# A change to a kernel

A Trainium2 kernel in Tile. Each change is traced through the code before it is run; then its result is given, and at the end why.

## The inputs

From the reference program:

~~~python
kernel_name = 'mk_adaln_attn_ffn_d2_seqx_r4_682ef0'
~~~

The reference program's inputs, by name, type and shape:

~~~text
x: float32 [2, 1024, 256]
cond_8: float32 [2, 8]
L0_cond_weight: float32 [8, 256, 256]
L0_cond_mask: float32 [256, 256]
L0_cond_bias: float32 [256]
L0_attn_wq: float32 [2, 256, 128]
L0_attn_wk: float32 [2, 256, 128]
L0_attn_wv: float32 [2, 256, 128]
L0_attn_wo: float32 [256, 256]
L0_cond2_W_up: float32 [8, 512, 256]
L0_cond2_b_up: float32 [8, 512]
L0_cond2_W_gate: float32 [8, 512, 256]
L0_cond2_b_gate: float32 [8, 512]
L0_cond2_W_down: float32 [8, 256, 512]
L0_cond2_b_down: float32 [8, 256]
L0_ffn_Wg: float32 [8, 256]
L0_ffn_W1: float32 [8, 256, 1024]
L0_ffn_W2: float32 [8, 512, 256]
L1_cond_skill_gate: float32 [8, 256, 1024]
L1_cond_skill_up: float32 [8, 256, 1024]
L1_cond_skill_down: float32 [8, 1024, 256]
L1_cond_shared_gate: float32 [256, 1024]
L1_cond_shared_up: float32 [256, 1024]
L1_cond_shared_down: float32 [1024, 256]
L1_attn_Wg: float32 [256, 256]
L1_attn_bg: float32 [256]
L1_attn_Wc: float32 [256, 256]
L1_attn_bc: float32 [256]
L1_cond2_W_base: float32 [256, 256]
L1_cond2_b_base: float32 [256]
L1_cond2_As: float32 [8, 16, 256]
L1_cond2_Bs: float32 [8, 256, 16]
L1_ffn_W1: float32 [1024, 256]
L1_ffn_b1: float32 [1024]
L1_ffn_W2: float32 [256, 1024]
L1_ffn_b2: float32 [256]
~~~

## The kernel

This version passes the check below. Parts that the changes do not touch are left out, as marked.

~~~python
from contextlib import ExitStack
import numpy as np
import concourse.bass as bass
import concourse.tile as tile
from concourse import mybir
from concourse.masks import make_identity
F32 = mybir.dt.float32
F16 = mybir.dt.float16
BF = mybir.dt.bfloat16
U32 = mybir.dt.uint32
AF = mybir.ActivationFunctionType
ALU = mybir.AluOpType
AX = mybir.AxisListType
PSUM = bass.MemoryType.PSUM
DRAM = bass.MemoryType.DRAM
P = 128
NT = 2048
TC = 4
CW = 512
E = 8
CAP = 640
NSC = 9216
def body(tc, A, out, dbg=None):
    nc = tc.nc
    act, dve, pool, pe = nc.scalar, nc.vector, nc.gpsimd, nc.tensor
    def opn(name, **kw):
        es = ExitStack()
        return es, es.enter_context(tc.tile_pool(name=name, bufs=1, reuse_waits="tile", **kw))
# ... lines 29 to 31 left out
    dp = s_dp.enter_context(tc.tile_pool(name="dp", bufs=1, space=DRAM))
    s_pt, pt = opn("pt", space=PSUM)
    s_ps, pss = opn("pss", space=PSUM)
    s_b0, lb0 = opn("lb0", side="left")
    s_b1, lb1 = opn("lb1", side="left")
# ... lines 37 to 39 left out
    def dump(name, ap):
        if dbg is not None and name in dbg:
            nc.sync.dma_start(dbg[name], ap)
    PT = [pt, 3]
    def psum(name, shape=(P, CW), dt=F32):
        return PT[0].tile(list(shape), dt, tag="t", name=name, bufs=PT[1])
    def mm3(ps, terms, start=True, stop=True):
        n = len(terms)
        for i, (wh, wl, ah, al) in enumerate(terms):
            pe.matmul(ps, lhsT=wh, rhs=ah, start=start and i == 0, stop=False)
            pe.matmul(ps, lhsT=wl, rhs=ah, start=False, stop=False)
        for i, (wh, wl, ah, al) in enumerate(terms):
            pe.matmul(ps, lhsT=wh, rhs=al, start=False, stop=stop and i == n - 1)
    def raw_tile(name):
        return wp.tile([P, 1024], F32, tag="raw", name=name, bufs=4)
    def pair_tile(p, tag, name, bufs):
        return p.tile([P, 2, 2, CW], F16, tag=tag, name=name, bufs=bufs)
    def split_w(hi, lo, src, scale, eng=None):
        if eng is pool:
            pool.tensor_scalar_mul(src, src, scale)
            act.copy(hi, src)
            pool.tensor_tensor(lo, src, hi, ALU.subtract)
            return
        act.activation(hi, src, AF.Copy, scale=scale)
        dve.scalar_tensor_tensor(lo, src, scale, hi, ALU.mult, ALU.subtract)
    def split_ps(dst, m, ps, bias=None, scale=1.0, cols=slice(0, CW)):
        hi, lo = dst[:, m, 0, cols], dst[:, m, 1, cols]
        if bias is not None:
            act.activation(hi, ps, AF.Identity, bias=bias)
            dve.scalar_tensor_tensor(lo, ps, bias, hi, ALU.add, ALU.subtract)
        else:
            act.activation(hi, ps, AF.Copy, scale=scale)
            dve.scalar_tensor_tensor(lo, ps, scale, hi, ALU.mult, ALU.subtract)
    def split_sb(dst, m, src, eng=None, cols=slice(0, CW)):
        act.copy(dst[:, m, 0, cols], src)
        (eng or dve).tensor_tensor(dst[:, m, 1, cols], src, dst[:, m, 0, cols], ALU.subtract)
    fl = lambda a: a.rearrange("p k o -> p (k o)")
    condbc = cp.tile([P, 2, E], F32, name="condbc")
    nc.sync.dma_start(fl(condbc), A["cond"].rearrange("b g -> (b g)").partition_broadcast(P))
    xres = []
    for t in range(TC):
        x_t = cp.tile([P, 2, CW], F32, name=f"xres{t}")
        xres.append(x_t)
    wraw = []
    for g2 in range(4):
        r = raw_tile(f"wc{g2}")
        for i in range(2):
            nc.sync.dma_start(
                r[:, i * 512:(i + 1) * 512], A["wc"][:, g2 * 1024 + i * 512:g2 * 1024 + (i + 1) * 512])
        wraw.append(r)
    qr0 = la1.tile([P, 1024], F32, tag="pf", name="qr0", bufs=2)
    qr1 = la1.tile([P, 1024], F32, tag="pf", name="qr1", bufs=2)
# ... lines 92 to 94 left out
    pb = cp.tile([P, 18], F32, name="pb")
# ... lines 96 to 98 left out
    rope = la2.tile([P, 3, 8, 32], F32, name="rope")
# ... lines 100 to 102 left out
    ident = cp.tile([P, P], F32, name="ident")
    make_identity(nc, ident)
    identb = cp.tile([P, P], BF, name="identb")
    pool.tensor_copy(identb, ident)
    cmask = cp.tile([P, P], BF, name="cmask")
    pool.memset(cmask, 0.0)
    pool.affine_select(out=cmask, in_=cmask, pattern=[[-1, P]], compare_op=ALU.is_ge,
                       fill=-1e30, base=0, channel_multiplier=1)
    tri = cp.tile([P, P], BF, name="tri")
    pool.memset(tri, 1.0)
    pool.affine_select(out=tri, in_=tri, pattern=[[1, P]], compare_op=ALU.is_gt,
                       fill=0.0, base=0, channel_multiplier=-1)
    c64 = cp.tile([64, P], F16, name="c64")
    pool.memset(c64, 64.0)
    onesb = cp.tile([P, P], BF, name="onesb")
    pool.memset(onesb, 1.0)
    zero = cp.tile([P, 256], F16, name="zero")
    pool.memset(zero, 0.0)
    xe = dp.tile([NSC, 512], F16, name="xe")
    eo = dp.tile([E * CAP, 256], F32, name="eo")
    zrow = xe[0:E * CAP].rearrange("(e p n) (g f) -> e p (n g) f", e=E, p=P, g=2)
    def zero_init(e):
        nc.sync.dma_start(zrow[e], zero.unsqueeze(1).to_broadcast([P, 2 * CAP // P, 256]))
    wb = []
    wt0 = la1.tile([P, 1024], F32, tag="ph", name="wt0", bufs=3)
    wt1 = la1.tile([P, 1024], F32, tag="ph", name="wt1", bufs=3)
    def w_bot(b):
        h = la2.tile([P, 2, 256], F16, name=f"wbh{b}")
        l = la2.tile([P, 2, 256], F16, name=f"wbl{b}")
        for k in range(2):
            acc = wt0[:, b * 512 + k * 256:b * 512 + (k + 1) * 256]
            for g in range(E):
                src = wraw[g // 2][:, (g % 2) * 512 + k * 256:(g % 2) * 512 + (k + 1) * 256]
                y = condbc[:, b, g:g + 1]
                if b == 0 and (k == 0 or g > 4):
                    if g == 0:
                        dve.tensor_scalar(acc, src, y, None, ALU.mult)
                    else:
                        dve.scalar_tensor_tensor(acc, src, y, acc, ALU.mult, ALU.add)
                elif g == 0:
                    act.activation(acc, src, AF.Copy, scale=y)
                else:
                    tmp = wt1[:, (g % 4) * 256:(g % 4 + 1) * 256]
                    act.activation(tmp, src, AF.Copy, scale=y)
                    pool.tensor_tensor(acc, acc, tmp, ALU.add)
        for k in range(2):
            acc = wt0[:, b * 512 + k * 256:b * 512 + (k + 1) * 256]
            dve.scalar_tensor_tensor(acc, acc, 32.0, qr0[:, k * 256:(k + 1) * 256], ALU.mult, ALU.mult)
            act.copy(h[:, k], acc)
            dve.tensor_tensor(l[:, k], acc, h[:, k], ALU.subtract)
        wb.append((h, l))
    w_bot(0)
    bs = cp.tile([P, 18], F32, name="bs")
    act.mul(bs[:, 0:2], pb[:, 0:2], 32.0)
    act.mul(bs[:, 2:4], pb[:, 2:4], 0.5)
    act.mul(bs[:, 6:8], pb[:, 6:8], 64.0)
    wqh = la2.tile([P, 2, 768], F16, name="wqh")
    wql = la2.tile([P, 2, 768], F16, name="wql")
    split_w(wqh[:, 0, 0:512], wql[:, 0, 0:512], qr0[:, 512:1024], 16.0)
    split_w(wqh[:, 0, 512:768], wql[:, 0, 512:768], qr1[:, 0:256], 16.0)
    split_w(wqh[:, 1], wql[:, 1], qr1[:, 256:1024], 16.0)
    QK, VS, OS, PO, MX, LT = {}, {}, {}, {}, {}, [None]
    x1s = [None] * TC
    SQ = (0,3)
    LQ = []
    def qkv(t):
        b, j = t // 2, t % 2
        if j == 0:
            QK[b] = la1.tile([P, 4, 2, 1024], F16, tag="qk", name=f"qk{b}", bufs=2)
            VS[b] = la1.tile([P, 8, 2, 256], F16, tag="vs", name=f"vs{b}", bufs=2)
        xs = pair_tile(la2, "x0", f"x0s{t}", 1)
        for m in range(2):
            split_sb(xs, m, xres[t][:, m], dve if t == 0 else pool)
        hs = pair_tile(la2, "hs", f"hs{t}", 2)
        for mo in range(2):
            ps = psum(f"pc{t}{mo}")
            osl = slice(mo * P, (mo + 1) * P)
            h, l = wb[b]
            mm3(ps, [(h[:, k, osl], l[:, k, osl], xs[:, k, 0], xs[:, k, 1]) for k in range(2)])
            split_ps(hs, mo, ps, bias=bs[:, mo:mo + 1])
        dump(f"hs{t}", hs)
        vs = VS[b]
        for tb in range(4):
            kc = 4 * j + tb
            tsl = slice(tb * P, (tb + 1) * P)
            hp_ = [(hs[:, k, 0, tsl], hs[:, k, 1, tsl]) for k in range(2)]
            big = pss.tile([P, 1024], F32, tag="s", name=f"pa{t}{tb}", bufs=2) if t in SQ and tb % 2 else None
            ps = psum(f"pq{t}{tb}") if big is None else big[:, 0:CW]
            mm3(ps, [(*hp_[k], wqh[:, k, 0:512], wql[:, k, 0:512]) for k in range(2)])
            pv = ps.rearrange("p (h d) -> p h d", h=4)
            pr = pv[:, :, 0:64].rearrange("p h (e i) -> p h e i", e=2)
            ra = la2.tile([P, 4, 2, 32], F32, tag="ra", name="ra", bufs=2)
            rb = la2.tile([P, 4, 2, 32], F32, tag="rb", name="rb", bufs=2)
            cs_ = rope[:, 0, kc].unsqueeze(1).unsqueeze(1).to_broadcast([P, 4, 2, 32])
            sn_ = rope[:, 1:3, kc].unsqueeze(1).to_broadcast([P, 4, 2, 32])
            dve.tensor_tensor(ra, pr, cs_, ALU.mult)
            dve.tensor_tensor(rb, pr[:, :, ::-1, :], sn_, ALU.mult)
            lp_ = pool.tensor_tensor(ra, ra, rb, ALU.add)
            qh = la2.tile([P, 4, 2, P], F16, tag="qh", name="qh", bufs=2)
            rv = ra.rearrange("p h e i -> p h (e i)")
            act.copy(qh[:, :, 0, 0:64], rv)
            pool.tensor_tensor(qh[:, :, 1, 0:64], rv, qh[:, :, 0, 0:64], ALU.subtract)
            act.activation(qh[:, :, 0, 64:128], pv[:, :, 64:128], AF.Copy, scale=1.0 / 64)
            dve.scalar_tensor_tensor(qh[:, :, 1, 64:128], pv[:, :, 64:128], 1.0 / 64, qh[:, :, 0, 64:128], ALU.mult, ALU.subtract)
            tr = nc.sync.dma_start_transpose(QK[b].rearrange("p a l t -> p (a l) t")[:, :, kc * P:(kc + 1) * P],
                                        qh.rearrange("p h l d -> p (h l d)"))
            LT[0] = tr = tr.ins
            if t < 2:
                with tc.issue_after(tr):
                    zero_init(4 * t + tb)
            ps = psum(f"pv{t}{tb}", (P, 256)) if big is None else big[:, CW:CW + 256]
            mm3(ps, [(*hp_[k], wqh[:, k, 512:768], wql[:, k, 512:768]) for k in range(2)])
            LQ[:] = [lp_.ins, act.activation(vs[:, kc, 0], ps, AF.Copy, scale=1.0 / 64).ins]
            dve.scalar_tensor_tensor(vs[:, kc, 1], ps, 1.0 / 64, vs[:, kc, 0], ALU.mult, ALU.subtract)
    SC = 1.0 / (64.0 * 128.0)
    LN256 = 5.545177444479562
    def att_scores(b, qt, heads):
        nk = (qt + 1) * P
        nh = len(heads)
        qsl = slice(qt * P, (qt + 1) * P)
        s = pss.tile([P, 1024], F32, tag="s", name=f"s{b}{qt}{heads[0]}", bufs=2)
        for i, hd in enumerate(heads):
            qs, ks = QK[b][:, hd], QK[b][:, 2 + hd]
            for c0 in range(0, nk, CW):
                c1 = min(nk, c0 + CW)
# ... lines 228 to 234 left out
        if heads[0] == 0:
            MX[b, qt] = la1.tile([P, 4, 2], F32, tag="mx", name=f"mx{b}{qt}", bufs=4)
        mx = MX[b, qt]
        h0 = heads[0]
        if nh == 2:
            dve.tensor_reduce(mx[:, 0], s.rearrange("p (h n) -> p h n", h=2)[:, :, 0:nk], AX.X, ALU.max)
        else:
            dve.tensor_reduce(mx[:, 0, h0:h0 + 1], s[:, 0:nk], AX.X, ALU.max)
        dve.tensor_scalar(mx[:, 1, h0:h0 + nh], mx[:, 0, h0:h0 + nh], -SC, LN256, ALU.mult, ALU.add)
        pf = la1.tile([P, 1024], F32, tag="pf", name="pf", bufs=2)
        ph = la1.tile([P, 2048], F16, tag="ph", name="ph", bufs=3)
        phv = ph[:, 0:nh * 2 * nk].rearrange("p (h l n) -> p h l n", h=nh, l=2)
        pfv = pf[:, 0:nh * nk].rearrange("p (h n) -> p h n", h=nh)
        for i, hd in enumerate(heads):
            act.activation(pfv[:, i], s[:, i * CW:i * CW + nk], AF.Exp, bias=mx[:, 1, hd:hd + 1], scale=SC,
                           accum_out=mx[:, 2, hd:hd + 1])
        act.copy(phv[:, :, 0], pfv)
        half = 0 if nh * nk < 512 else (nk * 5 // 8 // 32 * 32 if nh == 1 else nk // 2)
        if half:
            dve.tensor_tensor(phv[:, :, 1, 0:half], pfv[:, :, 0:half], phv[:, :, 0, 0:half], ALU.subtract)
        pool.tensor_tensor(phv[:, :, 1, half:nk], pfv[:, :, half:nk], phv[:, :, 0, half:nk], ALU.subtract)
        pT = la1.tile([P, 16, P], F16, tag="pT", name="pT", bufs=3)
        nc.sync.dma_start_transpose(pT[:, 0:nh * 2 * (qt + 1)], ph[:, 0:nh * 2 * nk])
        return pT
    def att_out(b, qt, heads, pT):
        vs = VS[b]
        if (b, qt // 4) not in OS:
            OS[b, qt // 4] = pair_tile(la1, "os", f"os{b}{qt // 4}", 2)
        if heads[0] == 0:
            PO[b, qt] = pss.tile([P, 2, P], F32, tag="o", name=f"po{b}{qt}", bufs=1)
        po = PO[b, qt]
        n = qt + 1
        for i, hd in enumerate(heads):
            vsl = slice(hd * P, (hd + 1) * P)
            o = i * 2 * n
            mm3(po[:, hd], [(pT[:, o + kc], pT[:, o + n + kc], vs[:, kc, 0, vsl], vs[:, kc, 1, vsl]) for kc in range(n)])
        if heads[-1] == 1:
            mx = MX[b, qt]
            dve.reciprocal(mx[:, 3], mx[:, 2])
            on = la1.tile([P, 2, P], F32, tag="on", name=f"on{b}{qt}", bufs=1)
            oq = la1.tile([P, 2, 2, P], F16, tag="oq", name=f"oq{b}{qt}", bufs=2)
# ... lines 276 to 280 left out
    def att_proj(b, j, cols):
        t = 2 * b + j
        os_ = OS[b, j]
        if x1s[t] is None:
            x1s[t] = pair_tile(lb[b], "x1", f"x1s{t}", 2)
        for mo in range(2):
            ps = pss.tile([P, CW], F32, tag="o", name=f"pw{t}{mo}{cols.start}", bufs=1)[:, cols]
            osl = slice(mo * P, (mo + 1) * P)
            mm3(ps, [(woh[:, k, osl], wol[:, k, osl], os_[:, k, 0, cols], os_[:, k, 1, cols]) for k in range(2)])
            xr = xres[t][:, mo, cols]
            dve.scalar_tensor_tensor(xr, ps, 1.0 / 128, xr, ALU.mult, ALU.add)
            split_sb(x1s[t], mo, xr, cols=cols)
        if cols.stop == CW:
            dump(f"x1_{t}", xres[t])
    def attention(b, order, lag=2):
# ... lines 296 to 298 left out
        pts = {}
        for i in range(len(seq) + lag):
            if i < len(seq):
                pts[i] = att_scores(b, *seq[i])
            if i >= lag:
                qt, heads = seq[i - lag]
                att_out(b, qt, heads, pts.pop(i - lag))
                if heads[-1] == 1:
                    j, r4 = qt // 4, qt % 4
                    if (b, j) == (1, 1):
                        if r4 % 2:
                            att_proj(b, j, slice((r4 - 1) * P, (r4 + 1) * P))
                    elif r4 == 3:
                        att_proj(b, j, slice(0, CW))
    qkv(0)
    lq0 = LQ[:]
    w_bot(1)
    qkv(1)
    r = raw_tile("rwo")
    woh = la1.tile([P, 2, 256], F16, name="woh")
    wol = la1.tile([P, 2, 256], F16, name="wol")
    with tc.issue_after(LT[0]):
        nc.sync.dma_start(r[:, 0:512], A["wo"])
    split_w(fl(woh), fl(wol), r[:, 0:512], 16.0)
    lt1 = LT[0]
    attention(0, range(8))
    qkv(2)
    qkv(3)
    s_a2.close()
    s_c2, hp = opn("hp", side="left")
    WgT = cp.tile([P, 2, E], F32, name="WgT")
    nc.sync.dma_start(WgT, A["WgT"])
    iota8 = cp.tile([P, E], F32, name="iota8")
    nc.sync.dma_start(iota8, A["iota8"].partition_broadcast(P))
    trash = cp.tile([P, 2, 16], F32, name="trash")
    nc.sync.dma_start(trash, A["trash"])
    gidx = cp.tile([P, 2, 16], U32, name="gidx")
    gates = cp.tile([P, 2, 16], F32, name="gates")
    cum = cp.tile([P, 17, E], BF, name="cum")
    dve.memset(cum[:, 0], 0.0)
    scat = []
    c2w = {}
    CE = (dve,pool)
    def c2_weights(b):
        lp = lb[b]
        r = nc.sync.value_load(cix[0:1, b, 0:1], min_val=0, max_val=7)
        bpk = lp.tile([P, 266], F32, name=f"bpk{b}")
        nc.sync.dma_start(bpk, A["bpk"][bass.ds(r, 1)].rearrange("o p f -> p (o f)"))
        wsp = lp.tile([P, 4096], F16, name=f"c2w{b}")
        wdn_hi = lp.tile([P, 4, 264], F16, name=f"wdnh{b}")
        wdn_lo = lp.tile([P, 4, 264], F16, name=f"wdnl{b}")
        for c in range(4):
            rw = raw_tile(f"c2r{b}{c}")
            nc.sync.dma_start(rw, A["c2"][bass.ds(r, 1), :, c * 1024:(c + 1) * 1024].rearrange("o p f -> p (o f)"))
            if c < 2:
                split_w(wsp[:, c * 2048:c * 2048 + 1024], wsp[:, c * 2048 + 1024:(c + 1) * 2048], rw, 64.0, CE[b])
            elif c == 2:
                split_w(wdn_hi[:, :, 0:256], wdn_lo[:, :, 0:256], rw.rearrange("p (k o) -> p k o", k=4), 64.0, CE[b])
            else:
                pm = psum(f"pm{b}", (P, 4, E))
                for hc in range(4):
                    for k in range(2):
                        pe.matmul(pm[:, hc], lhsT=rw[:, k * 512 + hc * P:k * 512 + (hc + 1) * P], rhs=WgT[:, k],
                                  start=k == 0, stop=k == 1)
                split_w(wdn_hi[:, :, 256:264], wdn_lo[:, :, 256:264], pm, 64.0)
        bdx = raw_tile(f"bdx{b}")
        brow = bdx[:, 512:776]
        dve.tensor_scalar_mul(brow[:, 0:256], bpk[:, 10:266], 64.0)
        bdk = bdx[:, 0:256].rearrange("p (k m) -> p k m", k=2)
        dve.tensor_copy(bdk, bpk[:, 8:10].unsqueeze(2).to_broadcast([P, 2, P]))
        pl = psum(f"pl{b}", (P, E))
        for k in range(2):
            pe.matmul(pl, lhsT=bdk[:, k], rhs=WgT[:, k], start=k == 0, stop=k == 1)
        dve.tensor_scalar_mul(brow[:, 256:264], pl, 64.0)
        bw = lp.tile([64, 264], F16, name=f"bw{b}")
        dve.memset(bw, 0.0)
        act.copy(bw[0:1], brow[0:1])
        act.copy(bw[32:33], brow[32:33])
        dve.tensor_tensor(bw[32:33], brow[32:33], bw[32:33], ALU.subtract)
        bx = lp.tile([P, 12], F32, name=f"bx{b}")
        dve.tensor_scalar_mul(bx[:, 0:8], bpk[:, 0:8], 64.0)
        dve.tensor_scalar_mul(bx[:, 8:12], bpk[:, 0:4], 0.5)
        c2w[b] = (wsp, wdn_hi, wdn_lo, bw, bx)
    def route(t, b0, nb, zt, lg, ps):
        jb = 4 * t + b0
        jsl = slice(jb, jb + nb)
        rp = (hp, hp, cp)[t] if t < 3 else lw
        lm = rp.tile([P, nb, E], F32, tag=f"lm{max(t, 1)}", name=f"lm{jb}", bufs=2)
        li = hp.tile([P, nb, E], U32, tag="li", name="li", bufs=2)
        for i in range(nb):
            dve.max(lm[:, i], lg[b0 + i])
            dve.max_index(li[:, i], lm[:, i], lg[b0 + i])
        lf = rp.tile([P, 2, nb], F32, tag=f"lf{max(t, 1)}", name=f"lf{jb}", bufs=2)
        dve.tensor_copy(lf, li[:, :, 0:2].rearrange("p t k -> p k t"))
        oh = hp.tile([P, 2, nb, E], F32, tag="oh", name="oh", bufs=2)
        dve.tensor_tensor(oh, iota8.unsqueeze(1).unsqueeze(1).to_broadcast([P, 2, nb, E]),
                          lf.unsqueeze(3).to_broadcast([P, 2, nb, E]), ALU.is_equal)
        sel = hp.tile([P, nb, E], BF, tag="sel", name="sel", bufs=2)
        dve.tensor_tensor(sel, oh[:, 0], oh[:, 1], ALU.add)
        pp = ps[:, 264:264 + nb * E].rearrange("p (t e) -> p t e", e=E)
        pe.matmul(pp, lhsT=onesb, rhs=cum[:, jb].unsqueeze(1).to_broadcast([P, nb, E]), start=True, stop=False)
        pe.matmul(pp, lhsT=tri, rhs=sel, start=False, stop=nb == 1)
        for i in range(nb - 1):
            pe.matmul(pp[:, i + 1:nb], lhsT=onesb, rhs=sel[:, i].unsqueeze(1).to_broadcast([P, nb - 1 - i, E]),
                      start=False, stop=i == nb - 2)
        for i in range(nb):
            dve.tensor_tensor(cum[:, jb + i + 1], cum[:, jb + i], sel[:, i], ALU.add)
        base = hp.tile([P, 2, nb], F32, tag="base", name="base", bufs=2)
        dve.tensor_scalar_mul(base, lf, float(CAP))
        dve.tensor_tensor(oh, oh, pp.unsqueeze(1).to_broadcast([P, 2, nb, E]), ALU.mult)
        pos = rp.tile([P, 2, nb], F32, tag=f"pos{max(t, 1)}", name=f"pos{jb}", bufs=2)
        dve.tensor_reduce(pos, oh, AX.X, ALU.add)
        ia = hp.tile([P, 2, nb], F32, tag="ia", name="ia", bufs=2)
        ib = hp.tile([P, 2, nb], F32, tag="ib", name="ib", bufs=2)
        dve.scalar_tensor_tensor(ib, pos, float(CAP) - 0.5, trash[:, :, jsl], ALU.is_gt, ALU.mult)
        dve.scalar_tensor_tensor(ia, pos, float(CAP), base, ALU.min, ALU.add)
        sidx = rp.tile([P, 2, nb], U32, tag=f"sidx{max(t, 1)}", name=f"sidx{jb}", bufs=2)
        RT[:] = [dve.tensor_tensor(sidx, ia, ib, ALU.max).ins]
        for i in range(nb):
            for k in range(2):
                ins = pool.indirect_dma_start(out=xe, out_offset=bass.IndirectOffsetOnAxis(ap=sidx[:, k, i:i + 1], axis=0),
                                              in_=zt[b0 + i].rearrange("p a d -> p (a d)"), in_offset=None)
                for q in scat:
                    tc.declare_no_dep(ins.ins, q.ins, reason="disjoint rows")
                scat.append(ins)
        def rest():
            rq = hp if t < 2 else lw
            keep = rq.tile([P, 2, nb], F32, tag=f"keep{t // 2}", name="keep", bufs=2)
            dve.tensor_scalar(keep, pos, float(CAP) - 0.5, None, ALU.is_lt)
            dve.tensor_scalar(pos, pos, float(CAP - 1), None, ALU.min)
            gi = rq.tile([P, 2, nb], F32, tag=f"gi{t // 2}", name="gi", bufs=2)
            dve.tensor_scalar(gi, lf, -384.0, 3584.0, ALU.mult, ALU.add)
            dve.scalar_tensor_tensor(gi, pos, 511.5, gi, ALU.is_gt, ALU.mult)
            dve.scalar_tensor_tensor(pos, lf, 512.0, pos, ALU.mult, ALU.add)
            dve.tensor_tensor(gidx[:, :, jsl], gi, pos, ALU.add)
            gd = rq.tile([P, 2, nb], F32, tag=f"gd{t // 2}", name="gd", bufs=2)
            dve.tensor_tensor(gd[:, 1], lm[:, :, 1], lm[:, :, 0], ALU.subtract)
            act.activation(gd[:, 1], gd[:, 1], AF.Exp, scale=1.0 / 4096)
            dve.tensor_scalar_add(gd[:, 0], gd[:, 1], 1.0)
            dve.reciprocal(gd[:, 0], gd[:, 0])
# ... lines 439 to 443 left out
    def moe_weights(e):
        if e % 6 < 2:
            if not mx3:
                mx3.extend(lw.tile([P, 2, 2, 1024], F16, tag=f"ex0{i}", name=f"mx{i}") for i in range(3))
            w2 = mx3[2 * (e % 6)]
            chunks = [w2[:, 0], w2[:, 1], mx3[1][:, e % 6]]
        else:
            wsp = mp.tile([P, 3, 2, 1024], F16, tag="ws", name=f"mw{e}", bufs=4)
# ... lines 452 to 454 left out
        def load(c):
            rw = raw_tile(f"mr{e}{c}")
            nc.sync.dma_start(rw, A["moe"][e, :, c * 1024:(c + 1) * 1024])
            raws.append(rw)
        def split(c):
            split_w(chunks[c][:, 0], chunks[c][:, 1], raws[c], 64.0)
# ... lines 461 to 463 left out
    cmx = cp.tile([P, 2, E], F32, name="cmx")
    cix = cp.tile([P, 2, E], U32, name="cix")
    rwx = cp.tile([P, 2, E], F32, name="rwx")
    rsum = cp.tile([P, 2, 1], F32, name="rsum")
    rmx = cp.tile([P, 2, E], F32, name="rmx")
    rix = cp.tile([P, 2, E], U32, name="rix")
    wsum = cp.tile([P, 2, 1], F32, name="wsum")
    we = cp.tile([P, 2, 2], F32, name="we")
    wex = cp.tile([P, 2, 2], F32, name="wex")
    for b in range(2):
        dve.max(cmx[:, b], condbc[:, b])
        dve.max_index(cix[:, b], cmx[:, b], condbc[:, b])
    dve.tensor_tensor(rwx, condbc, cmx[:, :, 0:1].to_broadcast([P, 2, E]), ALU.subtract)
    act.activation(rwx, rwx, AF.Exp)
    dve.tensor_reduce(rsum, rwx, AX.X, ALU.add)
    dve.reciprocal(rsum, rsum)
    dve.tensor_tensor(rwx, rwx, rsum.to_broadcast([P, 2, E]), ALU.mult)
    for b in range(2):
        dve.max(rmx[:, b], rwx[:, b])
        dve.max_index(rix[:, b], rmx[:, b], rwx[:, b])
    dve.tensor_reduce(wsum, rmx[:, :, 0:2], AX.X, ALU.add)
    dve.reciprocal(wsum, wsum)
    dve.tensor_tensor(we, rmx[:, :, 0:2], wsum.to_broadcast([P, 2, 2]), ALU.mult)
    dve.tensor_scalar_mul(wex, we, 1.0 / 12.0)
    dve.scalar_tensor_tensor(we, we, 1.0 - 1.0 / 12.0, wex, ALU.mult, ALU.add)
    dve.tensor_scalar_mul(we, we, 64.0)
    hids, PZ, RT, ZA = {}, [None], [], []
    def c2_up(t, cols=slice(0, CW)):
        wsp, _, _, _, bx = c2w[t // 2]
        n = cols.stop - cols.start
        if t not in hids:
            hids[t] = hp.tile([P, 4, 2, CW], F16, tag="hid", name=f"hid{t}", bufs=2)
        hid = hids[t]
        for hc in range(4):
            pu, pg = psum(f"pu{t}{hc}", (P, n)), psum(f"pg{t}{hc}", (P, n))
            for ps, base in ((pu, 0), (pg, 2048)):
                mm3(ps, [(wsp[:, base + k * 512 + hc * P:base + k * 512 + (hc + 1) * P],
                          wsp[:, base + 1024 + k * 512 + hc * P:base + 1024 + k * 512 + (hc + 1) * P],
                          x1s[t][:, k, 0, cols], x1s[t][:, k, 1, cols]) for k in range(2)])
            th = hp.tile([P, CW], F32, tag="silu", name="silu", bufs=2)[:, 0:n]
            us = hp.tile([P, CW], F32, tag="us", name="us", bufs=2)[:, 0:n]
            act.activation(th, pu, AF.Tanh, bias=bx[:, 8 + hc:9 + hc], scale=1.0 / 128)
            act.activation(us, pu, AF.Identity, bias=bx[:, hc:hc + 1])
            dve.scalar_tensor_tensor(th, th, 1.0, us, ALU.add, ALU.mult)
            dve.scalar_tensor_tensor(th, pg, bx[:, 4 + hc:5 + hc], th, ALU.add, ALU.mult)
            act.activation(hid[:, hc, 0, cols], th, AF.Copy, scale=1.0 / 128)
            dve.scalar_tensor_tensor(hid[:, hc, 1, cols], th, 1.0 / 128, hid[:, hc, 0, cols], ALU.mult, ALU.subtract)
    def c2_down(t, blocks):
        _, wdn_hi, wdn_lo, bw, _ = c2w[t // 2]
        hid = hids[t]
        if blocks[0] == 0:
            hids[t, "z"] = ({}, {})
        zt, lg = hids[t, "z"]
        nb = 1 if t < 2 else 2
        zp = hp if t < 3 else PZ[0]
        for tb in blocks[::2]:
            z = zp.tile([P, 2, 2, 256], F16, tag="zt", name=f"zt{t}{tb}", bufs=3)
            if t < 2:
                pss_ = [psum(f"pz{t}{tb + i}").unsqueeze(1) for i in range(2)]
            else:
                pss_ = [pss.tile([P, 2, CW], F32, tag="s", name=f"pz{t}{tb}", bufs=2)]
            for j, ps in enumerate(pss_):
                for i in range(nb):
                    tsl = slice((tb + j + i) * P, (tb + j + i + 1) * P)
                    pe.matmul(ps[:, i, 0:264], lhsT=c64, rhs=bw, start=True, stop=False)
                    mm3(ps[:, i, 0:264], [(hid[:, hc, 0, tsl], hid[:, hc, 1, tsl], wdn_hi[:, hc], wdn_lo[:, hc])
                                          for hc in range(4)], start=False)
                js = slice(j, j + nb)
                ZA[:] = [act.activation(z[:, js, 0], ps[:, :, 0:256], AF.Copy, scale=1.0 / 64).ins]
                dve.scalar_tensor_tensor(z[:, js, 1], ps[:, :, 0:256], 1.0 / 64, z[:, js, 0], ALU.mult, ALU.subtract)
                for i in range(nb):
                    zt[tb + j + i] = z[:, j + i]
                    lg[tb + j + i] = ps[:, i, 256:264]
        def go():
            with tc.high_priority():
                return route(t, blocks[0], len(blocks), zt, lg, ps[:, nb - 1])
        return go
    with tc.issue_after(lt1):
# ... lines 542 to 545 left out
    with tc.issue_after(LT[0]):
        c2_weights(1)
    c2_down(0, [0, 1, 2, 3])()()
    c2_down(1, [0, 1, 2, 3])()()
    c2_up(2)
    rests = [c2_down(2, [0, 1])(), c2_down(2, [2, 3])()]
    s_a1.close()
    s_zp, PZ[0] = opn("zp", side="left")
    s_lw, lw = opn("lw", side="right")
    s_xb, xb = opn("xb", side="right")
    split0 = moe_weights(0)
    lor = raw_tile("lor")
    nc.sync.dma_start(lor, A["lora"])
    c2_up(3, slice(0, 256))
    c2_up(3, slice(256, 512))
    rests.append(c2_down(3, [0, 1])())
    rests.append(c2_down(3, [2, 3])())
    with tc.issue_after(RT[0]), tc.issue_after(ZA[0]):
        for c in range(3):
            split0(c)
    s_ps.close()
    s_pt.close()
    s_pt, pt = opn("pt2", space=PSUM)
    PT[:] = [pt, 4]
    s_pa, pa = opn("pa", space=PSUM)
    s_zp.close()
    s_c2.close()
    s_b1.close()
    s_b0.close()
    def load_mlp(name, src, dscale, pl_, tag):
        ws = []
        for hf in range(3):
            w = pl_.tile([P, 2, 2, 1024], F16, tag=f"{tag}{hf}", name=f"{name}{hf}")
            ws.append(w)
            def go(hf=hf, w=w):
                for c in range(2):
                    rw = raw_tile(f"{name}r{hf}{c}")
                    nc.sync.dma_start(rw, src((2 * hf + c) * 1024))
                    sc_ = 64.0 if (hf < 2 or dscale is None) else dscale
                    split_w(w[:, c, 0], w[:, c, 1], rw, sc_)
            yield go
        return ws
    def start_mlp(*a):
        g = load_mlp(*a)
        gos = []
        while True:
            try:
                gos.append(next(g))
            except StopIteration as st:
                return st.value, gos
    def load_ex(b, k):
        r = nc.sync.value_load(rix[0:1, b, k:k + 1], min_val=0, max_val=7)
        return start_mlp(f"ex{b}{k}", lambda o: A["l1"][bass.ds(r, 1), :, o:o + 1024].rearrange("o p f -> p (o f)"),
                         we[:, b, k:k + 1], lw if k == 0 else gp, f"ex{k}")
# ... lines 600 to 603 left out
    def prep_gru():
        for nm in ("mWg", "mWc"):
            rw = raw_tile("r" + nm)
            nc.sync.dma_start(rw[:, 0:512], A[nm])
            h = lw.tile([P, 2, 256], F16, name=nm + "h")
            l = lw.tile([P, 2, 256], F16, name=nm + "l")
            split_w(fl(h), fl(l), rw[:, 0:512], 16.0)
            wgc[nm] = (h, l)
    def prep_lora():
        wrow = lw.tile([P, 2], F32, name="wrow")
        nc.sync.dma_start(wrow, A["condr"])
        for b in range(2):
            bw = lw.tile([P, 256], F32, tag="bw", name=f"bw{b}")
# ... lines 617 to 620 left out
            wf = raw_tile(f"wf{b}")
            dve.tensor_tensor(wf[:, 0:512], lor[:, 512:1024], fl(ps), ALU.add)
            h = lw.tile([P, 2, 256], F16, name=f"weh{b}")
            l = lw.tile([P, 2, 256], F16, name=f"wel{b}")
            split_w(fl(h), fl(l), wf[:, 0:512], 64.0)
            weff.append((h, l))
    ones = lw.tile([P, P], F32, name="ones")
    pool.memset(ones, 1.0)
    tst = {}
    def tern_sum(i):
        nm = ("fW1", "fW2")[i]
        tw = lw.tile([P, 2048], F16, name="t" + nm)
        st = lw.tile([P, 8], F32, name=f"st{i}")
        rws = []
        tst[i] = (tw, st, rws)
        for c in range(2):
            rw = raw_tile(f"rt{i}{c}")
            nc.sync.dma_start(rw, A[nm][:, c * 1024:(c + 1) * 1024])
            dve.tensor_reduce(st[:, c:c + 1], rw, AX.X, ALU.add, apply_absolute_value=True)
            rws.append(rw)
        dve.tensor_tensor(st[:, 2:3], st[:, 0:1], st[:, 1:2], ALU.add)
    def tern_round(i):
        tw, st, rws = tst[i]
        ps = psum(f"pst{i}", (P, 1))
        pe.matmul(ps, lhsT=ones, rhs=st[:, 2:3], start=True, stop=True)
        dve.tensor_scalar(st[:, 3:4], ps, 1.0 / 262144, 1e-8, ALU.mult, ALU.max)
        dve.tensor_scalar_mul(st[:, 4:5], st[:, 3:4], 0.5)
        dve.tensor_scalar_mul(st[:, 5:6], st[:, 3:4], -0.5)
        for c in range(2):
            tsl = slice(c * 1024, (c + 1) * 1024)
            dve.tensor_scalar(tw[:, tsl], rws[c], st[:, 5:6], None, ALU.is_lt)
            dve.scalar_tensor_tensor(tw[:, tsl], rws[c], st[:, 4:5], tw[:, tsl], ALU.is_gt, ALU.subtract)
        tern.append(tw)
    with tc.issue_after(RT[0]):
        prep_lora()
    todo = rests + todo[:2] + [prep_gru] + todo[2:] + [lambda: tern_sum(0), lambda: tern_round(0), lambda: tern_sum(1), lambda: tern_round(1)]
    s_mo, mp = opn("mo", side="left")
    NL = 5
    def moe_load(e, s0, n, tag):
        xt = mp.tile([P, 4, n], F16, tag="xt" + tag, name=f"xt{e}{tag}", bufs=2)
        rows = xe[e * CAP + s0:e * CAP + s0 + n]
        nc.sync.dma_start_transpose(xt, rows)
        return xt
    LD, LG = [], []
    def moe_run(e, xt, s0, n, tag, extra=None, mid=None):
        wsp = mw[e]
        hh = mp.tile([P, 4, 2, n], F16, tag="hh" + tag, name=f"hh{e}{tag}", bufs=2)
        for hc in range(4):
            pi, pg = psum(f"mi{e}{tag}{hc}", (P, n)), psum(f"mg{e}{tag}{hc}", (P, n))
            for ps, off in ((pi, hc * P), (pg, 512 + hc * P)):
                mm3(ps, [(wsp[k][:, 0, off:off + P], wsp[k][:, 1, off:off + P],
                          xt[:, k], xt[:, 2 + k]) for k in range(2)])
            g = mp.tile([P, n], F32, tag="mgel", name="mgel", bufs=3)
            ia_ = act.activation(g, pi, AF.Gelu, scale=1.0 / 4096)
            id_ = dve.tensor_tensor(g, g, pg, ALU.mult)
            LG[:] = [act.copy(hh[:, hc, 0], g).ins]
            LD[:] = [(pool if tag == "a" else dve).tensor_tensor(hh[:, hc, 1], g, hh[:, hc, 0], ALU.subtract).ins]
            if extra is not None and hc < 3:
                with tc.issue_after(ia_.ins), tc.issue_after(id_.ins):
                    extra(hc)
        if mid is not None:
            mid(0)
        for s5 in range(n // P):
            ps = pa.tile([P, 256], F32, tag="acc", name=f"me{e}{tag}{s5}", bufs=4)
            ssl = slice(s5 * P, (s5 + 1) * P)
            mm3(ps, [(hh[:, hc, 0, ssl], hh[:, hc, 1, ssl],
                      wsp[2][:, 0, hc * 256:(hc + 1) * 256],
                      wsp[2][:, 1, hc * 256:(hc + 1) * 256]) for hc in range(4)])
            eb = xb.tile([P, 256], F32, tag="eb", name=f"eb{e}{tag}{s5}", bufs=3)
            act.activation(eb, ps, AF.Copy, scale=2.0 ** -18)
            r0 = e * CW + s5 * P if tag == "a" else E * CW + e * P
            nc.sync.dma_start(eo[r0:r0 + P], eb)
# ... lines 693 to 717 left out
    def gather(t):
        for tb in range(4):
            jb = 4 * t + tb
            gt = xb.tile([P, 2, 256], F32, tag="gt", name=f"gt{jb}", bufs=4)
            for k in range(2):
                pool.indirect_dma_start(out=gt[:, k], out_offset=None, in_=eo[0:E * CW] if t == 0 else eo,
                                        in_offset=bass.IndirectOffsetOnAxis(ap=gidx[:, k, jb:jb + 1], axis=0))
            cts[jb] = gt
    def weigh(jb):
        gt = cts[jb]
        dve.tensor_scalar(gt[:, 0], gt[:, 0], gates[:, 0, jb:jb + 1], None, ALU.mult)
        dve.scalar_tensor_tensor(gt[:, 0], gt[:, 1], gates[:, 1, jb:jb + 1], gt[:, 0], ALU.mult, ALU.add)
    def combine(t):
        xs = pair_tile(xb, "x2", f"x2s{t}", 2)
        for tb in range(4):
            jb = 4 * t + tb
            ct = cts.pop(jb)[:, 0]
            ps = psum(f"pt{jb}", (P, 2, P))
            for m in range(2):
                pe.transpose(ps[:, m], ct[:, m * P:(m + 1) * P], ident)
            bsl = slice(tb * P, (tb + 1) * P)
            dve.tensor_tensor(xres[t][:, :, bsl], xres[t][:, :, bsl], ps, ALU.add)
        for m in range(2):
            split_sb(xs, m, xres[t][:, m])
        x2s[t] = xs
        dump(f"x2_{t}", xres[t])
    for i, e in enumerate(range(E - NL, E)):
# ... lines 745 to 748 left out
        if NL - 3 <= i < NL - 1:
            with tc.issue_after(LD[0]):
                for jb in range(2):
                    weigh(2 * (i - NL + 3) + jb)
    with tc.issue_after(LG[0]):
        act.preload_act_table(AF.Gelu_apprx_tanh)
# ... lines 755 to 758 left out
    LAG = 2
    def l1_steps(t, mlps):
# ... lines 761 to 763 left out
        def up(i):
            if i == 0:
                st["acc"] = [pa.tile([P, CW], F32, tag="acc", name=f"ac{t}{mo}", bufs=4) for mo in range(2)]
# ... lines 767 to 772 left out
            g = gp.tile([P, CW], F32, tag="lgel", name="lgel", bufs=3)
            ia_ = act.activation(g, pg, AF.Gelu_apprx_tanh, scale=1.0 / 64)
            id_ = dve.tensor_tensor(g, g, pu, ALU.mult)
            GL[:] = [ia_.ins, id_.ins]
            hl = gp.tile([P, 2, CW], F16, tag="lhl", name="lhl", bufs=4)
            act.copy(hl[:, 0], g)
            dve.tensor_tensor(hl[:, 1], g, hl[:, 0], ALU.subtract)
            st[i] = hl
        def down(i):
            mi, hc = seq[i]
            w = mlps[mi][2]
            hl = st.pop(i)
            dsl = [slice((hc % 4) * 256 + mo * P, (hc % 4) * 256 + (mo + 1) * P) for mo in range(2)]
            n = len(seq)
            for mo in range(2):
                pe.matmul(st["acc"][mo], lhsT=w[:, hc // 4, 0, dsl[mo]], rhs=hl[:, 0], start=i == 0, stop=False)
                pe.matmul(st["acc"][mo], lhsT=w[:, hc // 4, 1, dsl[mo]], rhs=hl[:, 0], start=False, stop=False)
            for mo in range(2):
                pe.matmul(st["acc"][mo], lhsT=w[:, hc // 4, 0, dsl[mo]], rhs=hl[:, 1], start=False, stop=i == n - 1)
        def step(i):
            if i < len(seq):
                up(i)
            if i >= LAG:
                down(i - LAG)
        return [lambda i=i: step(i) for i in range(len(seq) + LAG)], st
    last = {}
    GL = []
    def gru(t, accs):
        cs = pair_tile(gp, "act", f"cs{t}", 5)
        for mo in range(2):
            split_ps(cs, mo, accs[mo], scale=1.0 / 64)
        dump(f"cs{t}", cs)
        x3 = pair_tile(gp, "act", f"x3s{t}", 5)
        lc = gp.tile([P, 2], F32, tag="lc", name=f"lc{t}", bufs=2)
        for mo in range(2):
# ... lines 808 to 812 left out
            ga = gp.tile([P, CW], F32, tag="ga", name="ga", bufs=2)
            ca = gp.tile([P, CW], F32, tag="ca", name="ca", bufs=2)
            act.activation(ga, pg, AF.Tanh, bias=bs[:, 2 + mo:3 + mo], scale=1.0 / 2048)
            act.activation(ca, pc, AF.Tanh, bias=pb[:, 4 + mo:5 + mo], scale=1.0 / 1024)
            dve.tensor_scalar(ga, ga, 0.5, 0.5, ALU.mult, ALU.add)
            init = 0.0 if t % 2 == 0 else last[t - 1][:, mo:mo + 1]
            hn = gp.tile([P, CW], F32, tag="hn", name="hn", bufs=2)
            dve.tensor_tensor_scan(hn, ga, ca, init, ALU.mult, ALU.add)
            if t % 2 == 0:
                dve.tensor_copy(lc[:, mo:mo + 1], hn[:, CW - 1:CW])
            dve.tensor_tensor(xres[t][:, mo], xres[t][:, mo], hn, ALU.add)
            split_sb(x3, mo, xres[t][:, mo])
        last[t] = lc
        dump(f"x3_{t}", xres[t])
        return x3
    def lora(t, x3):
        ys = pair_tile(gp, "act", f"ys{t}", 5)
        wh, wl = weff[t // 2]
        for mo in range(2):
            osl = slice(mo * P, (mo + 1) * P)
            ps = psum(f"py{t}{mo}")
            mm3(ps, [(wh[:, k, osl], wl[:, k, osl], x3[:, k, 0], x3[:, k, 1]) for k in range(2)])
            split_ps(ys, mo, ps, bias=bs[:, 6 + mo:7 + mo])
        dump(f"ys{t}", ys)
        return ys
    def ffn_steps(t, ys):
        tw1, tw2 = tern
        st = {}
        def step(i):
            if i == 0:
                st["acc"] = [pa.tile([P, CW], F32, tag="acc", name=f"af{t}{mo}", bufs=4) for mo in range(2)]
            accs = st["acc"]
            if i < 8:
                fc = i
                ps = psum(f"pf{t}{fc}")
                for hl_ in range(2):
                    for k in range(2):
                        pe.matmul(ps, lhsT=tw1[:, k * 1024 + fc * P:k * 1024 + (fc + 1) * P], rhs=ys[:, k, hl_],
                                  start=k == 0 and hl_ == 0, stop=k == 1 and hl_ == 1)
                g = gp.tile([P, CW], F32, tag="lgel", name="fgel", bufs=3)
                act.activation(g, ps, AF.Gelu, bias=pb[:, 8 + fc:9 + fc], scale=1.0 / 64)
                hl = gp.tile([P, 2, CW], F16, tag="lhl", name="fhl", bufs=4)
                act.copy(hl[:, 0], g)
                dve.tensor_tensor(hl[:, 1], g, hl[:, 0], ALU.subtract)
                st[fc] = hl
            if i >= LAG:
                fc = i - LAG
                hl = st.pop(fc)
                tail = t == TC - 1 and i == 7 + LAG
                for hl_, mo in ((0, 0), (1, 0), (0, 1), (1, 1)) if tail else ((0, 0), (0, 1), (1, 0), (1, 1)):
                    pe.matmul(accs[mo], lhsT=tw2[:, fc * 256 + mo * P:fc * 256 + (mo + 1) * P], rhs=hl[:, hl_],
                              start=fc == 0 and hl_ == 0, stop=fc == 7 and hl_ == 1)
            if i == 7 + LAG:
                for mo in range(2):
                    ot = gp.tile([P, CW], F32, tag="ot", name="ot", bufs=2)
                    n = 256 if tail and mo else CW
                    for c in range(0, CW, n):
                        dve.scalar_tensor_tensor(ot[:, c:c + n], accs[mo][:, c:c + n], pb[:, 16 + mo:17 + mo],
                                                 xres[t][:, mo, c:c + n], ALU.add, ALU.add)
                        nc.sync.dma_start(out[:, mo, t * CW + c:t * CW + c + n], ot[:, c:c + n])
        return [lambda i=i: step(i) for i in range(8 + LAG)]
# ... lines 874 to 918 left out
def layout(inp):
    f = lambda n: np.asarray(inp[n])
    c = np.ascontiguousarray
    A = {}
    def kmaj(w, k):
        return w.reshape(k, P, -1).transpose(1, 0, 2).reshape(P, -1)
# ... lines 925 to 938 left out
    def km(w, k):
        e = w.shape[0]
        return w.reshape(e, k, P, -1).transpose(0, 2, 1, 3).reshape(e, P, -1)
# ... lines 942 to 968 left out
def kernel(**inputs):
    import concourse.bacc as bacc
    from concourse.bass_utils import run_bass_kernel_spmd
    arrays = layout(inputs)
    nc = bacc.Bacc("TRN2", target_bir_lowering=False, num_devices=1)
    A = {k: nc.dram_tensor(k, v.shape, mybir.dt.from_np(v.dtype), kind="ExternalInput").ap() for k, v in arrays.items()}
    out = nc.dram_tensor("out", (P, 2, NT), F32, kind="ExternalOutput").ap()
    with tile.TileContext(nc, schedule_with_timeline_sim=True) as tc:
        body(tc, A, out)
    r = run_bass_kernel_spmd(nc, [arrays], core_ids=[0])
    o = np.asarray(r.results[0]["out"])
    return np.ascontiguousarray(o.transpose(2, 1, 0).reshape(2, 1024, 256))
~~~

## The check

Each version is built for the chip and then run in the instruction-level simulator with its race detector on. The run must end, and the outputs must be finite and agree with the reference within bounds. A version can fail by a data race, a semaphore race, a deadlock, NaN or inf, wrong values, a read of memory that it has not written, or a refusal by the build. The simulator fills memory that was never written with NaN and refuses most reads of bytes that still belong to an earlier tile. Tile gives a tile its slot at its first write; tiles of one tag take their slots in the order in which the code first writes them, while other ready work may be reordered; a deadlock over slots is found when the kernel is built. The race detector takes semaphore waits and drains, with what follows from them, as order. Queue order serves between TensorE's matmuls and transposes, except in the row-tile case below; on another engine it does not order a compute instruction's write after an earlier compute instruction's read, whatever the distance. It also counts as data races, when nothing orders them, two engines on one PSUM bank and 32-partition quadrant, reads included; two matmuls from different row tiles of one tiling mode into one bank and quadrant; and two Pool instructions in which different Q7 cores both read or both write the same 16 partitions, the cores being counted from each operand's start partition. A wait on an engine's compute instruction covers its earlier compute instructions. Most reads of SBUF or PSUM bytes last written under another tensor's name are refused, padding included.

## Change 1, to the kernel above

~~~diff
--- before.py
+++ after.py
@@ -163,8 +163,6 @@
     split_w(wqh[:, 1], wql[:, 1], qr1[:, 256:1024], 16.0)
     QK, VS, OS, PO, MX, LT = {}, {}, {}, {}, {}, [None]
     x1s = [None] * TC
-    SQ = (0,3)
-    LQ = []
     def qkv(t):
         b, j = t // 2, t % 2
         if j == 0:
@@ -186,7 +184,7 @@
             kc = 4 * j + tb
             tsl = slice(tb * P, (tb + 1) * P)
             hp_ = [(hs[:, k, 0, tsl], hs[:, k, 1, tsl]) for k in range(2)]
-            big = pss.tile([P, 1024], F32, tag="s", name=f"pa{t}{tb}", bufs=2) if t in SQ and tb % 2 else None
+            big = pss.tile([P, 1024], F32, tag="s", name=f"pa{t}{tb}", bufs=2) if t in (0, 3) and tb % 2 else None
             ps = psum(f"pq{t}{tb}") if big is None else big[:, 0:CW]
             mm3(ps, [(*hp_[k], wqh[:, k, 0:512], wql[:, k, 0:512]) for k in range(2)])
             pv = ps.rearrange("p (h d) -> p h d", h=4)
@@ -197,7 +195,7 @@
             sn_ = rope[:, 1:3, kc].unsqueeze(1).to_broadcast([P, 4, 2, 32])
             dve.tensor_tensor(ra, pr, cs_, ALU.mult)
             dve.tensor_tensor(rb, pr[:, :, ::-1, :], sn_, ALU.mult)
-            lp_ = pool.tensor_tensor(ra, ra, rb, ALU.add)
+            pool.tensor_tensor(ra, ra, rb, ALU.add)
             qh = la2.tile([P, 4, 2, P], F16, tag="qh", name="qh", bufs=2)
             rv = ra.rearrange("p h e i -> p h (e i)")
             act.copy(qh[:, :, 0, 0:64], rv)
@@ -212,7 +210,7 @@
                     zero_init(4 * t + tb)
             ps = psum(f"pv{t}{tb}", (P, 256)) if big is None else big[:, CW:CW + 256]
             mm3(ps, [(*hp_[k], wqh[:, k, 512:768], wql[:, k, 512:768]) for k in range(2)])
-            LQ[:] = [lp_.ins, act.activation(vs[:, kc, 0], ps, AF.Copy, scale=1.0 / 64).ins]
+            act.activation(vs[:, kc, 0], ps, AF.Copy, scale=1.0 / 64)
             dve.scalar_tensor_tensor(vs[:, kc, 1], ps, 1.0 / 64, vs[:, kc, 0], ALU.mult, ALU.subtract)
     SC = 1.0 / (64.0 * 128.0)
     LN256 = 5.545177444479562
@@ -311,7 +309,6 @@
                     elif r4 == 3:
                         att_proj(b, j, slice(0, CW))
     qkv(0)
-    lq0 = LQ[:]
     w_bot(1)
     qkv(1)
     r = raw_tile("rwo")
@@ -338,7 +335,7 @@
     dve.memset(cum[:, 0], 0.0)
     scat = []
     c2w = {}
-    CE = (dve,pool)
+    CE = (dve, pool)
     def c2_weights(b):
         lp = lb[b]
         r = nc.sync.value_load(cix[0:1, b, 0:1], min_val=0, max_val=7)
@@ -383,12 +380,12 @@
         jb = 4 * t + b0
         jsl = slice(jb, jb + nb)
         rp = (hp, hp, cp)[t] if t < 3 else lw
-        lm = rp.tile([P, nb, E], F32, tag=f"lm{max(t, 1)}", name=f"lm{jb}", bufs=2)
+        lm = rp.tile([P, nb, E], F32, tag=f"lm{max(t, 1)}", name=f"lm{jb}", bufs=3)
         li = hp.tile([P, nb, E], U32, tag="li", name="li", bufs=2)
         for i in range(nb):
             dve.max(lm[:, i], lg[b0 + i])
             dve.max_index(li[:, i], lm[:, i], lg[b0 + i])
-        lf = rp.tile([P, 2, nb], F32, tag=f"lf{max(t, 1)}", name=f"lf{jb}", bufs=2)
+        lf = rp.tile([P, 2, nb], F32, tag=f"lf{max(t, 1)}", name=f"lf{jb}", bufs=3)
         dve.tensor_copy(lf, li[:, :, 0:2].rearrange("p t k -> p k t"))
         oh = hp.tile([P, 2, nb, E], F32, tag="oh", name="oh", bufs=2)
         dve.tensor_tensor(oh, iota8.unsqueeze(1).unsqueeze(1).to_broadcast([P, 2, nb, E]),
@@ -406,7 +403,7 @@
         base = hp.tile([P, 2, nb], F32, tag="base", name="base", bufs=2)
         dve.tensor_scalar_mul(base, lf, float(CAP))
         dve.tensor_tensor(oh, oh, pp.unsqueeze(1).to_broadcast([P, 2, nb, E]), ALU.mult)
-        pos = rp.tile([P, 2, nb], F32, tag=f"pos{max(t, 1)}", name=f"pos{jb}", bufs=2)
+        pos = rp.tile([P, 2, nb], F32, tag=f"pos{max(t, 1)}", name=f"pos{jb}", bufs=3)
         dve.tensor_reduce(pos, oh, AX.X, ALU.add)
         ia = hp.tile([P, 2, nb], F32, tag="ia", name="ia", bufs=2)
         ib = hp.tile([P, 2, nb], F32, tag="ib", name="ib", bufs=2)
@@ -514,14 +511,14 @@
         if blocks[0] == 0:
             hids[t, "z"] = ({}, {})
         zt, lg = hids[t, "z"]
-        nb = 1 if t < 2 else 2
+        nb = 1 if t < 2 else len(blocks)
         zp = hp if t < 3 else PZ[0]
         for tb in blocks[::2]:
-            z = zp.tile([P, 2, 2, 256], F16, tag="zt", name=f"zt{t}{tb}", bufs=3)
+            z = zp.tile([P, 2, 2, 256], F16, tag="zt", name=f"zt{t}{tb}", bufs=4 if t == 3 else 3)
             if t < 2:
                 pss_ = [psum(f"pz{t}{tb + i}").unsqueeze(1) for i in range(2)]
             else:
-                pss_ = [pss.tile([P, 2, CW], F32, tag="s", name=f"pz{t}{tb}", bufs=2)]
+                pss_ = [pss.tile([P, 2, CW], F32, tag="s", name=f"pz{t}{tb}", bufs=2)[:, 0:nb]]
             for j, ps in enumerate(pss_):
                 for i in range(nb):
                     tsl = slice((tb + j + i) * P, (tb + j + i + 1) * P)
@@ -559,7 +556,8 @@
     c2_up(3, slice(0, 256))
     c2_up(3, slice(256, 512))
     rests.append(c2_down(3, [0, 1])())
-    rests.append(c2_down(3, [2, 3])())
+    rests.append(c2_down(3, [2])())
+    rests.append(c2_down(3, [3])())
     with tc.issue_after(RT[0]), tc.issue_after(ZA[0]):
         for c in range(3):
             split0(c)
@@ -659,7 +657,11 @@
     def moe_load(e, s0, n, tag):
         xt = mp.tile([P, 4, n], F16, tag="xt" + tag, name=f"xt{e}{tag}", bufs=2)
         rows = xe[e * CAP + s0:e * CAP + s0 + n]
-        nc.sync.dma_start_transpose(xt, rows)
+        if e == 0 and n == CW:
+            for h in range(2):
+                nc.sync.dma_start_transpose(xt[:, :, h * 256:(h + 1) * 256], rows[h * 256:(h + 1) * 256])
+        else:
+            nc.sync.dma_start_transpose(xt, rows)
         return xt
     LD, LG = [], []
     def moe_run(e, xt, s0, n, tag, extra=None, mid=None):
~~~

### Trace

1. The diff, hunk by hunk.
 - `SQ`, `LQ`, `lp_` and `lq0` go; `(0, 3)` is inlined. The Pool add and the ACT copy in `qkv` stay.
 - `CE` gains a space.
 - `lm`, `lf`, `pos` go from `bufs=2` to 3, in `hp`, `cp` or `lw`. `sidx` keeps 2.
 - `c2_down`: `nb` becomes `len(blocks)` for t >= 2. Tag `zt` gets 4 slots when t == 3. The PSUM tile of tag `s` is sliced `[:, 0:nb]`.
 - Call `c2_down(3, [2, 3])` becomes `[2]` then `[3]`, so `rests` grows from 4 to 5.
 - `moe_load` for e == 0, n == 512 issues two DMA transposes of 256 rows each.

2. Removed names. `t in SQ` is replaced by the same tuple. `LQ` was only filled and copied to `lq0` in the printed lines, and no printed `issue_after` takes either. Some lines of `attention` and those just after `with tc.issue_after(lt1):` are left out, and a use there cannot be seen; the removal took no wait with it in printed code. The two instructions are still issued with the same operands, so Tile's dependencies are as before.

3. `c2_down` for t = 2. Calls are `[0, 1]` and `[2, 3]`, so `nb` = 2, `[:, 0:2]` is the whole tile, and `ps[:, nb - 1]` is bank 1 of the pair as before. For t < 2, `nb` = 1 and the psum list is untouched. Nothing changes there.

4. `c2_down(3, [0, 1])`: `blocks[0] == 0` makes the two dictionaries; one z tile holds blocks 0 and 1. `c2_down(3, [2])`: `blocks[::2]` is `[2]`, j = 0, i = 0, `tsl` = 256:384. `c2_down(3, [3])`: `tsl` = 384:512. The hid tile for t = 3 was filled by both `c2_up` halves, columns 0:256 and 256:512, so both slices are written. `zt[2]`, `zt[3]`, `lg[2]`, `lg[3]` are set from j + i = 0.

5. Is half of a z tile or PSUM tile read unwritten? With `js` = slice(0, 1), ACT writes `z[:, 0:1, 0]` and VectorE `z[:, 0:1, 1]`; the scatter reads `z[:, 0]`, 1024 bytes per partition, all of it written. In PSUM the matmuls write `ps[:, 0, 0:264]`; the evacuation reads `ps[:, :, 0:256]`, which the slice limits to one bank. The second half of each is never read.

6. `route(3, 2, 1, ...)`: `jb` = 14, `jsl` = 14:15. `pp` = columns 264:272 of `ps[:, 0]`, the bank of `lg[2]`. The first `pp` matmul has start=True; per the Trainium skill's PSUM page that clears bits over the bank and leaves the data, so the logits at 256:264 survive, and no matmul accumulates onto columns 0:264 afterwards. The `tri` matmul has `stop=nb == 1`, true, so the group ends there; `range(nb - 1)` is empty. `cum[:, 15]` = `cum[:, 14]` + sel. Then `route(3, 3, 1, ...)` reads `cum[:, 15]` and writes `cum[:, 16]`, the last of 17. The carry that the pairwise form built with `sel[:, 0]` through `onesb` now comes through `cum`, the same number; counts up to 16 per entry are exact in BF16. Ranks are equal to the old ones.

7. Bank conflict between the `pp` matmul and the ACT or VectorE reads of the same bank? Bank 0 now carries logits, z data and `pp` together, as the t < 2 path has. These are accesses to one PSUM tile, and Tile orders same-bank pairs of two engines within a tensor. The bias matmul and the following ones are on TensorE, full rows, queue order. Closed.

8. Slots at t = 3. Tag `s`: pz30, pz32, pz33 on two slots; pz33 waits for pz30, whose readers are the z copies, the max operations and the `oh` multiply of the first route, all emitted before. `rest` as printed does not read PSUM. Tag `zt`: three tiles, four slots. `lm3`, `lf3`, `pos3`: three tiles each held until `rest` runs much later, in `todo`. With two slots the third would have waited on a `rest` written after it; `bufs=3` closes that. For t = 2 in `cp`, two tiles on three slots.

9. `sidx3` has two slots and three tiles. Does `rest` hold it? Printed `rest` reads `pos`, `lf`, `lm`, not `sidx`; lines 439 to 443 are left out. From the printed readers the first `sidx` frees when its scatters complete, and these wait on z, `sidx` and the zeroing of `xe`, all earlier. The transient `li`, `oh`, `sel`, `base`, `ia`, `ib` free inside each route. No cycle appears.

10. Scatters: 2 + 1 + 1 blocks with k = 2 give eight at t = 3 as before, with each index column `sidx[:, k, i:i + 1]`. `declare_no_dep` runs over all earlier ones; the indices are unchanged, so disjointness is unchanged.

11. `rests` has one more member, and `todo` shifts by one place. Each `rest` uses `lw` tiles `keep1`, `gi1`, `gd1` with two slots, freed within itself as printed. The consumer of `todo` lies in left-out lines; a fixed count there could leave the last `tern_round` undone, but nothing printed says so. The `gidx` writes cover 12:14, 14:15 and 15:16, all columns of t = 3.

12. `moe_load(0, 0, 512, ...)`: `rows[0:256]` goes to `xt[:, :, 0:256]` and `rows[256:512]` to `xt[:, :, 256:512]`, each in [256, 512] F16, out [128, 4, 256]. The halves cover all 512 columns of all four chunks. The DMA page asks for 2-byte elements, partition dim a multiple of 16 and 32-byte alignment: 256 rows, a start at byte 512 and a row step of 1024 bytes fit. A stepped destination already occurs in `qkv`, where the slice `kc * P:(kc + 1) * P` of `QK` is written. Could the two corrupt each other? That page warns of different streams; both are issued from SP, one stream, with disjoint bytes. Each reads `xe` after the scatters, which Tile tracks for each DMA.

13. Space: `zp` gains one 2048-byte slot, after `s_a1.close()`; the small tiles gain at most some hundreds of bytes. The total cannot be formed from the printed lines, and the growth is small.

14. Weighing: no printed line gives a fault. The riskiest new access is the third `pos3`/`lm3`/`lf3` set held for a late `rest`; `bufs=3` closes it. The one-block PSUM read is closed by `[:, 0:nb]`. What is left is the unseen consumer of `todo` and the space total. The forecast is a pass.

Verdict before the run: it passes the check (chance of passing: 80 in 100).

### Result

The version passed the check.

## Why change 1 passed

A near version deadlocked:

~~~text
DeadlockException: Deadlock detected!
Tile lm15_3062 (needed by I-3064, InstMax from kernel.py::389) is waiting for a slot of tag 'lm3' of pool 'lw' (bufs=2); all of that tag's slots are held by lm12_2958, lm14_3015.
If the tiles on a line above must be live at the same time, raise bufs= for their tag or give some of them another tag.
  line 977, in kernel: with tile.TileContext(nc, schedule_with_timeline_sim=True) as tc:
~~~

From that version to this one (the hunks that bear on the fault; 7 others are left out):

~~~diff
--- before.py
+++ after.py
@@ -407,5 +404,5 @@
         dve.tensor_scalar_mul(base, lf, float(CAP))
         dve.tensor_tensor(oh, oh, pp.unsqueeze(1).to_broadcast([P, 2, nb, E]), ALU.mult)
-        pos = rp.tile([P, 2, nb], F32, tag=f"pos{max(t, 1)}", name=f"pos{jb}", bufs=2)
+        pos = rp.tile([P, 2, nb], F32, tag=f"pos{max(t, 1)}", name=f"pos{jb}", bufs=3)
         dve.tensor_reduce(pos, oh, AX.X, ALU.add)
         ia = hp.tile([P, 2, nb], F32, tag="ia", name="ia", bufs=2)
@@ -661,5 +658,9 @@
         xt = mp.tile([P, 4, n], F16, tag="xt" + tag, name=f"xt{e}{tag}", bufs=2)
         rows = xe[e * CAP + s0:e * CAP + s0 + n]
-        nc.sync.dma_start_transpose(xt, rows)
+        if e == 0 and n == CW:
+            for h in range(2):
+                nc.sync.dma_start_transpose(xt[:, :, h * 256:(h + 1) * 256], rows[h * 256:(h + 1) * 256])
+        else:
+            nc.sync.dma_start_transpose(xt, rows)
         return xt
     LD, LG = [], []
~~~

Splitting `c2_down(3, [2, 3])` into `[2]` and `[3]` makes three `route` calls for t = 3, so three tiles each of tags `lm3`, `lf3` and `pos3` are first written in `lw`: `lm12`, `lm14`, `lm15` for the first of them. Each stays live until its `rest`, which reads `lm[:, :, 1]`, `lf` and `pos`. The three `rest` closures only go into `rests` and then into `todo`, so their code is traced after all three `route` calls.

With `bufs=2` the third first write, `dve.max(lm[:, i], lg[b0 + i])` of block 15, needs a slot that only a later `rest` can free. The near version's message reports that wait: `lm15_3062` waits on tag `lm3` of pool `lw` with `lm12_2958` and `lm14_3015` holding both slots. `bufs=3` on `lm`, `lf` and `pos` removes the wait. The message names only `lm3`; that `lf3` and `pos3` would have stopped the build in turn is likely, not run.

In the kernel before the change t = 3 had two calls, so two slots were enough. `sidx` keeps two slots; its printed readers are the scatters, which do not wait for a `rest`. The rule used here, that a tile holds its slot until its last access, is inferred: the message shows the two earlier tiles still holding their slots, and the check's rule states only that a slot is taken at the first write.

The trace in hindsight. The forecast was right. Step 8 decided it: three `lm3`, `lf3` and `pos3` tiles "held until `rest` runs much later", closed by `bufs=3`; the near version's message confirms it for `lm3`. One clause of step 7 is false: the bias matmul is not on full rows, since `c64` and `bw` have 64 partitions; the matmuls after it in that bank contract over 128, so they are not other row tiles of its tiling mode, and the forecast did not turn on it. Step 9 on `sidx`, step 11 on `todo` and step 2 on `lq0` rested partly on left-out lines, and step 13 formed no total; the pass settles all four for the build and the simulator. The split transpose of step 12 passed in the simulator, which settles nothing about the chip.

To carry over. When a call is split so that a helper runs once more before its deferred closures run, count the tiles per tag that those closures still read and compare the count with `bufs`.
